# A change to a kernel

A Trainium2 kernel in raw Bass. Each change is traced through the code before it is run; then its result is given, and at the end why.

## The inputs

From the reference program:

~~~python
kernel_name = 'mk_metaformer_d4_conv_nchw256_r4_7f69bf'
~~~

The reference program's inputs, by name, type and shape:

~~~text
x: float32 [16, 64, 16, 16]
L0_conv_memory: float32 [1, 64, 1, 16]
L0_conv_W_qkv: float32 [384, 64]
L0_conv_W_out: float32 [64, 128]
L0_conv_b_out: float32 [64]
L0_conv_ln_g: float32 [64]
L0_conv_ln_b: float32 [64]
L0_ffn_router_w: float32 [8, 64]
L0_ffn_w1: float32 [8, 682, 64]
L0_ffn_w2: float32 [8, 64, 682]
L0_ffn_w3: float32 [8, 682, 64]
L1_conv_q1_w: float32 [32, 32]
L1_conv_q1_b: float32 [32]
L1_conv_q2_w: float32 [32, 32]
L1_conv_q2_b: float32 [32]
L1_conv_k1_w: float32 [32, 32]
L1_conv_k1_b: float32 [32]
L1_conv_k2_w: float32 [32, 32]
L1_conv_k2_b: float32 [32]
L1_conv_v1_w: float32 [32, 32]
L1_conv_v1_b: float32 [32]
L1_conv_v2_w: float32 [32, 32]
L1_conv_v2_b: float32 [32]
L1_conv_proj1_w: float32 [32, 32]
L1_conv_proj1_b: float32 [32]
L1_conv_proj2_w: float32 [32, 32]
L1_conv_proj2_b: float32 [32]
L1_conv_logit_scale: float32 [8, 1, 1]
L1_conv_mlp_w1: float32 [32, 2]
L1_conv_mlp_b1: float32 [32]
L1_conv_mlp_w2: float32 [8, 32]
L1_ffn_gate_w: float32 [64, 8]
L1_ffn_gate_b: float32 [8]
L1_ffn_W1: float32 [8, 64, 128]
L1_ffn_b1: float32 [8, 128]
L1_ffn_W2: float32 [8, 128, 64]
L1_ffn_b2: float32 [8, 64]
L2_conv_W: float32 [64, 64]
L2_conv_bias: float32 [64]
L2_ffn_Wg: float32 [64, 8]
L2_ffn_bg: float32 [8]
L2_ffn_W1: float32 [8, 64, 256]
L2_ffn_b1: float32 [8, 256]
L2_ffn_W2: float32 [8, 256, 64]
L2_ffn_b2: float32 [8, 64]
L3_conv_W: float32 [64, 64, 3, 3]
L3_ffn_router_w: float32 [8, 64]
L3_ffn_w1: float32 [8, 64, 64]
L3_ffn_b1: float32 [8, 64]
L3_ffn_w2: float32 [8, 64, 64]
L3_ffn_b2: float32 [8, 64]
~~~

## The kernel

This version passes the check below. Parts that the changes do not touch are left out, as marked.

~~~python
from contextlib import ExitStack
import numpy as np
import concourse.bass as bass
from concourse import mybir
F32 = mybir.dt.float32
F16 = mybir.dt.float16
BF16 = mybir.dt.bfloat16
ALU = mybir.AluOpType
ACT = mybir.ActivationFunctionType
AX = mybir.AxisListType
P = 128
C = 64
KC = C + 1
B = 16
SIDE = 16
N = SIDE * SIDE
T = B * N
NT = T // P
TPG = 4
GROUPS = NT // TPG
GTOK = TPG * P
BANK = 512
E = 8
HEADS0, DH0, MEM = 8, 16, 16
# ... lines 25 to 30 stand in the diff
REL = 2 * SIDE - 1
PADS = SIDE + 2
TOKEN_SCALE, WEIGHT_SCALE = 1024.0, 64.0
UNSCALE = 1.0 / (TOKEN_SCALE * WEIGHT_SCALE)
STAGE = 512
KG = 72
PARTS_AT = (0, 32, 64)
class Chain:
    def __init__(self, sem):
        self.sem, self.eng, self.base, self.k, self.i, self.per = sem, None, 0, 0, None, 0
    def on(self, eng):
        self.eng = eng
        return self
# ... lines 44 to 49 left out
    def link(self, ins):
        ins.then_inc(self.sem, 1)
        self.k += 1
        at = self.base + self.k
        if self.i is None:
            self.base, self.k = at, 0
        self.eng.wait_ge(self.sem, at if self.i is None else self.i * self.per + at)
def metaformer(nc, x, ident, wt_rank, selector_d, L0, F0, L1, F1, L2, F2, L3, F3, out, stop_after=99):
    ctx = ExitStack()
    with ctx:
        def sb(name, shape, dt=F32):
            return ctx.enter_context(nc.sbuf_tensor(name + "_sb", shape, dt))
        def sem(name):
            return ctx.enter_context(nc.semaphore(name))
        ps = ctx.enter_context(nc.psum_tensor("ps", [P, 8, BANK], F32))
        x_tok = sb("x_tok", [P, NT, C])
        xn_tok = sb("xn_tok", [P, NT, C])
        xn_ch = sb("xn_ch", [KC, T])
        idn = sb("idn", [P, P])
        idn16 = sb("idn16", [P, P], F16)
        rank = sb("rank", [P, E])
        sq = sb("sq", [P, NT, C])
        st = sb("st", [P, 4, NT])
        neg_half = sb("neg_half", [P, 1])
        rt = sb("rt", [P, 6, NT, E])
        rs = sb("rs", [P, 6, NT])
        HIDDEN0 = 4 * PAIR0 * P
        w16 = sb("w16", [P, 2, 2 * HIDDEN0], F16)
        w_stage = sb("w_stage", [P, 4 * STAGE])
        w2 = sb("w2", [P, 4 * PAIR0 * C])
        x16 = sb("x16", [P, T], F16)
        b1_col = sb("b1_col", [P, E * H_L2 // P])
        b2_rows = sb("b2_rows", [KG, C])
        b2_rest = sb("b2_rest", [KG, C])
        b2_parts = sb("b2_parts", [KG, 3, C], BF16)
        router_w = sb("router_w", [P, E])
        router16 = sb("router16", [P, 2, E], F16)
        router_b = sb("router_b", [P, E])
        selector = sb("selector", [KG, E + E // 2, P], BF16)
        gate_parts = sb("gate_parts", [P, NT, KG], BF16)
# ... lines 90 to 96 stand in the diff
        loaded = {k: sem(f"loaded_{k}") for k in ("x", "const", "l0", "f", "l1", "l2", "l3", "bias")}
        want = dict.fromkeys(loaded, 0)
        stored = sem("stored")
        def load(eng, key, dst, src):
            eng.dma_start(dst, src).then_inc(loaded[key], 16)
            want[key] += 16
        s_centred, s_squared = sem("norm_centred"), sem("norm_squared")
# ... lines 104 to 108 left out
        def norm_stage(eps, stacked=False):
# ... lines 110 to 114 left out
            halves = [slice(h * NT // 2, (h + 1) * NT // 2) for h in range(2)]
            def wide(v, s):
                return v.unsqueeze(2).broadcast_to((P, s.stop - s.start, C))
            with nc.Block() as block:
                if n0 == 0:
                    @block.sync
                    def _(sp):
                        load(sp, "x", x_tok[:, :, :], x)
                        load(sp, "const", idn[:, :], ident)
                        load(sp, "const", rank[:, :], wt_rank)
                @block.vector
                def _(dve):
# ... lines 127 to 130 left out
                    for s in halves:
                        c.link(nc.vector.tensor_reduce(st[:, 0, s], x_tok[:, s, :], AX.X, ALU.add, negate=True))
                        c.link(nc.vector.tensor_scalar(st[:, 0, s], st[:, 0, s], 1.0 / C, None, ALU.mult))
                        nc.vector.tensor_tensor(xn_tok[:, s, :], x_tok[:, s, :], wide(st[:, 0, s], s),
                                                ALU.add).then_inc(s_centred, 1)
                    for h, s in enumerate(halves):
                        dve.wait_ge(s_squared, 2 * n0 + h + 1)
                        c.link(nc.vector.tensor_reduce(st[:, 1, s], sq[:, s, :], AX.X, ALU.add))
                        nc.vector.tensor_scalar(st[:, 2, s], st[:, 1, s], 1.0 / C, float(eps),
                                                ALU.mult, ALU.add).then_inc(s_var, 1)
# ... lines 141 to 155 left out
                def _(act):
                    for h, s in enumerate(halves):
                        act.wait_ge(s_centred, 2 * n0 + h + 1)
                        nc.scalar.activation(sq[:, s, :], xn_tok[:, s, :], ACT.Square).then_inc(s_squared, 1)
# ... lines 160 to 188 left out
        def linear_attention():
# ... lines 190 to 225 left out
            with nc.Block() as block:
# ... lines 227 to 233 left out
                def _(act):
# ... lines 235 to 237 left out
                    nc.scalar.copy(v_mem[:, :], ps[0:MEM, 4, 128:128 + HID0]).then_inc(mem_kv, 1)
                    with act.Fori(0, GROUPS) as g:
                        nc.scalar.copy(x_grp[:, :], xn_ch[:, bass.ds(g * GTOK, GTOK)]).then_inc(x_copied, 1)
                        act.wait_ge(qv_ps, g + 1)
                        nc.scalar.copy(v_tok[:, :, :], v_ps).then_inc(v_copied, 1)
# ... lines 243 to 255 left out
                        nc.scalar.copy(q_ch[:, :], ps[:, 7, :]).then_inc(qt_copied, 1)
# ... lines 257 to 309 left out
                def _(pool):
                    with pool.Fori(0, GROUPS) as g:
                        pool.wait_ge(y_var, g + 1)
                        nc.gpsimd.tensor_tensor(y_st[:, 3, :], y_st[:, 2, :],
                                                neg_half[:, :].broadcast_to((P, TPG)), ALU.pow).then_inc(y_rstd, 1)
                @block.vector
                def _(dve):
# ... lines 317 to 320 left out
                    with dve.Fori(0, GROUPS) as g:
# ... lines 322 to 328 left out
                        nc.vector.tensor_tensor(nk_max[:, :, 1], nk_max[:, :, 0],
                                                nk_mem[:, :].broadcast_to((HID0, 2)), ALU.min).then_inc(k_max, 1)
                        dve.wait_ge(qv_ps, g + 1)
                        c.link(nc.vector.tensor_reduce(q_st[:, 0, :, :], q_ps, AX.X, ALU.max))
                        nc.vector.tensor_tensor(q_tok[:, :, :, :], q_ps,
                                                q_st[:, 0, :, :].unsqueeze(3).broadcast_to((P, TPG, HEADS0, DH0)),
                                                ALU.subtract).then_inc(q_shifted, 1)
# ... lines 336 to 362 left out
                        nc.vector.tensor_tensor(y, y, wide4(y_st[:, 0, :]), ALU.add).then_inc(y_sq_in, 1)
                        dve.wait_ge(y_sq, g + 1)
                        c.link(nc.vector.tensor_reduce(y_st[:, 1, :], y2, AX.X, ALU.add))
                        nc.vector.tensor_scalar(y_st[:, 2, :], y_st[:, 1, :], 1.0 / C, 1e-5,
                                                ALU.mult, ALU.add).then_inc(y_var, 1)
# ... lines 368 to 382 left out
        at = dict.fromkeys(("phase", "tiles", "acts", "muls", "selects", "chunks", "small"), 0)
# ... lines 384 to 392 left out
        def split_weights(chunks, engines):
            sp, act, dve = engines
            n0 = at["chunks"]
            if sp is not None:
                for n, (src, _) in enumerate(chunks):
                    m = n0 + n
                    width = src.shape[1]
                    if m >= 4:
                        sp.wait_ge(w_split, m - 3)
                    for half in range(2):
                        sp.dma_start(w_stage[half * C:(half + 1) * C, m % 4 * STAGE:m % 4 * STAGE + width],
                                     src).then_inc(w_loaded[m % 4], 16)
# ... lines 405 to 411 left out
            if dve is not None:
                for n, (src, col) in enumerate(chunks):
# ... lines 414 to 416 left out
                    nc.vector.scalar_tensor_tensor(w16[:, 1, col:col + width],
                                                   w_stage[:, m % 4 * STAGE:m % 4 * STAGE + width], WEIGHT_SCALE,
                                                   w16[:, 0, col:col + width], ALU.mult,
                                                   ALU.subtract).then_inc(w_split, 1)
# ... lines 421 to 427 left out
        def experts(tiles, func, swiglu, gating, F, add_tokens=False):
# ... lines 429 to 467 left out
            with nc.Block() as block:
                @block.tensor
                def _(pe):
# ... lines 471 to 482 left out
                    def hidden(i, k):
# ... lines 484 to 486 left out
                        col = tiles[j][0]
# ... lines 488 to 502 left out
                    def gate(i, k):
# ... lines 504 to 509 left out
                        nc.tensor.matmul(ps[:, bank, :], selector[:, tiles[j][2], :],
                                         gate_t[:, bass.ds(g * GTOK, GTOK)], start=True, stop=True).then_inc(gate_ps, 1)
                    def step(i, k):
                        hidden(i, k)
                        if (tile := tile_of(k, i, -1)) is not None:
                            j, count, g = tile
                            if j == 0 and group_of(k, i, J + 1) is not None:
                                pe.wait_ge(y_copied, g + GROUPS * p0)
                                pe.sem_inc(y_bank_free, 1)
# ... lines 519 to 525 left out
                            last = nc.tensor.matmul(ps[half * C:(half + 1) * C, Y, :],
                                                    w2[:, tiles[j][1]:tiles[j][1] + C], hid[:, j % 4, :],
                                                    start=(j < (2 if swiglu else 1)), stop=(j >= J - 2),
                                                    skip_group_check=True)
# ... lines 530 to 544 left out
                def _(act):
                    act.wait_ge(exp_in, p0 + 1)
                    nc.scalar.activation(rt[:, 1, :, :], rt[:, 1, :, :], ACT.Exp).then_inc(exp_done, 1)
# ... lines 548 to 551 left out
                    def step(i, k):
                        if (tile := tile_of(k, i, 0)) is not None:
                            j, count, g = tile
                            if swiglu and new_select[j]:
                                act.wait_ge(gate_ps, g * SPG + (gp0 + select_no[j] + 1))
                                nc.scalar.copy(gate_sb[:, select_no[j] % 3, :], ps[:, GATE, :]).then_inc(gate_copied, 1)
# ... lines 558 to 561 left out
                        if (g := group_of(k, i, Y_COPY)) is not None:
                            act.wait_ge(y_ps, g + (GROUPS * p0 + 1))
                            nc.scalar.copy(y_sb[:, :], ps[:, Y, :]).then_inc(y_copied, 1)
# ... lines 565 to 567 left out
                def _(dve):
# ... lines 569 to 581 left out
                    nc.vector.tensor_tensor(ex, logits, wide(mx), ALU.subtract).then_inc(exp_in, 1)
# ... lines 583 to 621 left out
                    def step(i, k):
# ... lines 623 to 635 left out
                        if (g := group_of(k, i, Y_ADD)) is not None:
# ... lines 637 to 639 left out
                            for half in range(2):
                                nc.vector.tensor_tensor(xg, xg, yt[:, :, half, :], ALU.add).then_inc(added, 1)
# ... lines 642 to 683 left out
        def relative_bias():
# ... lines 685 to 689 left out
            b_ps, b_hid, b_ps2, b_sig, b_tab, b_dram = (sem(f"bias_{n}") for n in ("ps", "hid", "ps2", "sig", "tab", "dram"))
            cuts = [(0, BANK), (BANK, REL * REL)]
            with nc.Block() as block:
                @block.sync
                def _(sp):
                    for dst, src in ((tab, L1["tab"]), (m1, L1["m1"]), (m2, L1["m2"])):
                        load(sp, "bias", dst[:, :], src)
                    sp.wait_ge(b_tab, 1)
# ... lines 698 to 701 left out
                    sp.wait_ge(b_dram, 16 * SIDE)
                    for i in range(SIDE):
                        r0 = i % (SIDE // 2) * SIDE
                        load(sp, "l1", rel_bias[r0:r0 + SIDE, i // (SIDE // 2), :, :],
                             bands[:, :, SIDE - 1 - i:REL - i, :].rearrange("j h k l -> j h (k l)"))
                @block.tensor
                def _(pe):
# ... lines 709 to 713 left out
                    for k, (a, b) in enumerate(cuts):
                        last = nc.tensor.matmul(ps[0:HEADS1, 2 + k, 0:b - a], m2[:, :], hid[:, a:b], start=True, stop=True)
                    last.then_inc(b_ps2, 1)
                @block.scalar
                def _(act):
# ... lines 719 to 723 left out
                    for k, (a, b) in enumerate(cuts):
                        last = nc.scalar.activation(table[:, a:b], ps[0:HEADS1, 2 + k, 0:b - a], ACT.Sigmoid)
                    last.then_inc(b_sig, 1)
                @block.vector
                def _(dve):
                    dve.wait_ge(b_sig, 1)
                    nc.vector.tensor_scalar(table[:, :], table[:, :], -16.0, None, ALU.mult).then_inc(b_tab, 1)
        def attention():
            qkv_w = sbl("qkv_w", [KC, 3 * C])
            proj_w = sbl("proj_w", [KC, C])
# ... lines 734 to 751 stand in the diff
            setup, w_ready, sums_inverted = sem("l1_setup"), sem("l1_w_ready"), sem("l1_sums_inverted")
            rooted, inverted = sem("l1_rooted"), sem("l1_inverted")
            split, turned, t_copied = sem("l1_split"), sem("l1_turned"), sem("l1_t_copied")
            with nc.Block() as block:
                @block.sync
                def _(sp):
                    load(sp, "l1", qkv_w[:, :], L1["qkv_w"])
                    load(sp, "l1", proj_w[:, :], L1["proj_w"])
# ... lines 760 to 766 stand in the diff
                    with act.Fori(0, GROUPS) as g:
                        nc.scalar.copy(x_grp[:, :], xn_ch[:, bass.ds(g * GTOK, GTOK)]).then_inc(x_copied, 1)
                        act.wait_ge(qkv_ps, g + 1)
                        nc.scalar.copy(qk[:, bass.ds(g * TPG, TPG), :], ps[:, 0:TPG, 0:2 * C])
                        nc.scalar.copy(vals[:, bass.ds(g * TPG, TPG), :, 0:DH1],
                                       ps[:, 0:TPG, 2 * C:3 * C].rearrange("p t (h d) -> p t h d", d=DH1))
                        nc.scalar.activation(sq_qk[:, :, :], ps[:, 0:TPG, 0:2 * C], ACT.Square).then_inc(qk_sq, 1)
# ... lines 774 to 784 left out
                def _(dve):
                    dve.wait_ge(loaded["l1"], want["l1"])
                    for n in range(3):
                        w = qkv_w[0:C, n * C:(n + 1) * C]
                        nc.vector.tensor_tensor(w, w, idn[0:C, 0:C], ALU.add).then_inc(w_ready, 1)
                    with dve.Fori(0, GROUPS) as g:
                        dve.wait_ge(qk_sq, g + 1)
                        nc.vector.tensor_reduce(norm[:, 0, bass.ds(g * TPG, TPG), :],
                                                sq_qk[:, :, :].rearrange("p t (h d) -> p t h d", d=DH1),
                                                AX.X, ALU.add).then_inc(sums, 1)
            with nc.Block() as block:
                @block.vector
                def _(dve):
# ... lines 798 to 800 left out
                    sq_ = scale[:, 0:HEADS1]
                    dve.wait_ge(setup, 1)
                    nc.vector.tensor_scalar(sq_, sq_, float(np.log(np.float32(1.0 / 0.01))), None, ALU.min).then_inc(setup, 1)
                    dve.wait_ge(rooted, 2)
                    c.link(nc.vector.tensor_scalar(sq_, sq_, -1.0, None, ALU.mult))
                    c.link(nc.vector.reciprocal(y, y))
                    c.link(nc.vector.tensor_tensor(t, y, y, ALU.mult))
                    c.link(nc.vector.tensor_tensor(t, t, ss, ALU.mult))
                    c.link(nc.vector.tensor_scalar(t, t, -0.5, 1.5, ALU.mult, ALU.add))
                    c.link(nc.vector.tensor_tensor(y, y, t, ALU.mult))
                    c.link(nc.vector.tensor_tensor(y, y, scale[:, :].unsqueeze(1).broadcast_to((P, NT, 2 * HEADS1)),
                                                   ALU.mult))
                @block.scalar
                def _(act):
# ... lines 815 to 817 left out
                    nc.scalar.activation(scale[:, 0:HEADS1], scale[:, 0:HEADS1], ACT.Exp).then_inc(rooted, 1)
            with nc.Block() as block:
                @block.vector
                def _(dve):
                    c = dve_chain.on(dve)
                    qk5 = low[:, :, :].rearrange("p t (w h d) -> p t w h d", w=2, d=DH1)
                    with dve.Fori(0, GROUPS) as g:
                        c.loop(g, 5)
                        c.link(nc.vector.tensor_tensor(
                            low[:, :, :].rearrange("p t (h d) -> p t h d", d=DH1),
                            qk[:, bass.ds(g * TPG, TPG), :].rearrange("p t (h d) -> p t h d", d=DH1),
                            norm[:, 1, bass.ds(g * TPG, TPG), :].unsqueeze(3).broadcast_to((P, TPG, 2 * HEADS1, DH1)),
                            ALU.mult))
# ... lines 831 to 842 stand in the diff
                def _(pe):
                    pe.sem_inc(turned, 1)
                    with pe.Fori(0, GROUPS) as g:
                        pe.wait_ge(split, g + 1)
                        pe.wait_ge(t_copied, g + 1)
                        for b in range(2):
                            for w in range(2):
                                for s in range(2):
                                    for j in range(2):
# ... lines 852 to 858 stand in the diff
                def _(act):
                    nc.scalar.copy(idn16[:, :], idn[:, :]).then_inc(t_copied, 1)
                    with act.Fori(0, GROUPS) as g:
                        act.wait_ge(turned, g + 2)
                        for b in range(2):
                            last = nc.scalar.copy(qk_t[:, bass.ds(2 * g + b, 1), :].rearrange("p a n -> p (a n)"),
                                                  ps[:, b, :].bitcast(F16))
                        last.then_inc(t_copied, 1)
            fetched = [sem("l1_fetched_even"), sem("l1_fetched_odd")]
# ... lines 868 to 873 stand in the diff
            STEP = 2 * UPI
# ... lines 875 to 883 stand in the diff
                    return None
                return i * STEP + n if not isinstance(i, int) else STEP * i + n, n % UPI
            def image(k, i, off):
                if (k - off) % UPI:
                    return None
                r = (k - off) // UPI
# ... lines 890 to 896 stand in the diff
                    step(0, k)
                with eng.Fori(1, last) as i:
                    for k in range(STEP):
                        step(i, k)
                for k in range(STEP + O_ADD):
                    step(last, k)
            with nc.Block() as block:
# ... lines 904 to 909 stand in the diff
                    fetch(1, 1)
# ... lines 911 to 916 stand in the diff
                    def scores(k, i):
                        if (unit := units(k, i, AHEAD)) is None:
                            return
# ... lines 920 to 926 stand in the diff
                                ps[:, (k + AHEAD) % SB, a * N:(a + 1) * N],
                                qk_b[r:r + 32, q, 0, a, nt, :],
                                qk_b[r:r + 32, q, 1, a, :, :].rearrange("p j n -> p (j n)"),
                                start=True, stop=True)
# ... lines 931 to 951 stand in the diff
                                for m in range(2):
# ... lines 953 to 969 stand in the diff
                        scores(k, 0)
                    stream(pe, step)
                @block.scalar
                def _(act):
                    def step(i, k):
                        if (unit := units(k, i, 0)) is not None:
                            act.wait_ge(shifted, unit[0] + 1)
                            for a in range(2):
                                last = nc.scalar.activation(prob[:, k % SB, a, :], prob[:, k % SB, a, :], ACT.Exp,
                                                            bias=nmax[:, k % SB, a:a + 1], scale=-1.0)
# ... lines 980 to 989 stand in the diff
                    c = dve_chain.on(dve)
                    def step(i, k):
                        if (unit := units(k, i, 0)) is not None:
                            nt, hp = unit[1] // 4, unit[1] % 4
                            dve.wait_ge(s_ps, unit[0] + 1)
                            dve.sem_inc(scores_seen, 1)
                            for a in range(2):
                                last = nc.vector.tensor_tensor_reduce(
                                    out=prob[:, k % SB, a, :], in0=ps[:, k % SB, a * N:(a + 1) * N],
                                    in1=rel_bias[:, nt, hp + 4 * a, :], scale=1.0, scalar=3e38,
                                    op0=ALU.add, op1=ALU.min, accum_out=nmax[:, k % SB, a:a + 1])
# ... lines 1001 to 1018 stand in the diff
            x_one = sbl("x2_one", [KC, GTOK])
            x_zero = sbl("x2_zero", [KC, GTOK])
            x_sq = sbl("x2_sq", [KC, GTOK])
            ones = sbl("x2_ones", [KC, P])
            tx = sbl("tx", [P, TPG, C])
            norm_p = sbl("norm_p", [P, TPG])
            dots = sbl("dots", [P, TPG, N])
            inv = sbl("inv_norm", [P, TPG, N])
            copied, tx_ps, nrm_ps, dot_ps, relu_d, tx_copied, sim, o_ps, ones_set = (
                sem(f"l2_{n}") for n in ("copied", "tx_ps", "nrm_ps", "dot_ps", "relu", "tx_copied", "sim", "o_ps", "ones_set"))
            with nc.Block() as block:
                @block.sync
                def _(sp):
                    load(sp, "l2", map_w[:, :], L2)
                @block.scalar
                def _(act):
                    nc.scalar.activation(x_zero[C:KC, :], xn_ch[C:KC, 0:GTOK], ACT.Copy, scale=0.0)
                    with act.Fori(0, GROUPS) as g:
                        xg = xn_ch[:, bass.ds(g * GTOK, GTOK)]
                        nc.scalar.copy(x_one[:, :], xg)
                        nc.scalar.copy(x_zero[0:C, :], xn_ch[0:C, bass.ds(g * GTOK, GTOK)])
                        nc.scalar.activation(x_sq[:, :], xg, ACT.Square).then_inc(copied, 1)
                        act.wait_ge(tx_ps, g + 1)
                        nc.scalar.copy(tx[:, :, :], ps[:, 6, 0:TPG * C].rearrange("p (t c) -> p t c", t=TPG)).then_inc(tx_copied, 1)
                        act.wait_ge(dot_ps, g + 1)
                        nc.scalar.activation(dots[:, :, :], ps[:, 0:2, :].rearrange("p b (t n) -> p (b t) n", n=N),
                                             ACT.Relu).then_inc(relu_d, 1)
                @block.tensor
                def _(pe):
                    pe.wait_ge(loaded["l2"], want["l2"])
                    pe.wait_ge(ones_set, 1)
                    with pe.Fori(0, GROUPS) as g:
# ... lines 1051 to 1074 left out
                        last.then_inc(o_ps, 1)
                @block.vector
                def _(dve):
# ... lines 1078 to 1080 left out
                    with dve.Fori(0, GROUPS) as g:
# ... lines 1082 to 1092 left out
                        dve.wait_ge(o_ps, g + 1)
# ... lines 1094 to 1097 left out
        def convolution():
# ... lines 1099 to 1103 left out
            signed, filled, o_ps, w_ready, added = (
                sem(f"l3_{n}") for n in ("signed", "filled", "o_ps", "w_ready", "added"))
            with nc.Block() as block:
# ... lines 1107 to 1110 left out
                def _(act):
# ... lines 1112 to 1114 left out
                    with act.Fori(0, B // 2) as i:
                        for q in range(2):
                            act.wait_ge(o_ps, 2 * i + q + 1)
                            src = xn_ch[0:C, bass.ds(i * (2 * N) + q * N, N)].rearrange("c (i j) -> c i j", j=SIDE)
# ... lines 1119 to 1121 left out
                            nc.scalar.copy(img[C:P, q, 1, 0:SIDE, :SIDE - 1], src[:, :, 1:]).then_inc(filled, 1)
                @block.tensor
                def _(pe):
                    pe.sem_inc(o_ps, 2)
                    pe.wait_ge(w_ready, 1)
                    with pe.Fori(0, B // 2) as i:
                        for q in range(2):
# ... lines 1129 to 1137 left out
                            last.then_inc(o_ps, 1)
                @block.vector
                def _(dve):
                    c = dve_chain.on(dve)
                    dve.sem_inc(added, 2)
# ... lines 1143 to 1147 left out
                    nc.vector.tensor_tensor(cw[:, :, :], sign[:, :, :], clip[:, :, :], ALU.add).then_inc(w_ready, 1)
                    with dve.Fori(0, B // 2) as i:
                        for q in range(2):
                            dve.wait_ge(o_ps, 2 * i + q + 3)
                            xb = x_tok[:, bass.ds(4 * i + 2 * q, 2), :]
                            nc.vector.tensor_tensor(xb, xb, ps[:, q, 0:2 * C].rearrange("p (t c) -> p t c", t=2),
                                                    ALU.add).then_inc(added, 1)
# ... lines 1155 to 1164 left out
        def sbl(name, shape, dt=F32):
            return local[-1].enter_context(nc.sbuf_tensor(f"{name}_stage{len(local)}", shape, dt))
# ... lines 1167 to 1170 left out
        def constants():
            sel32 = ones_.rearrange("k (s p) -> k s p", p=P)
            with nc.Block() as block:
                @block.sync
                def _(sp):
                    sp.dma_start(sel32, selector_d).then_inc(sel_loaded, 16)
# ... lines 1177 to 1211 left out
            stage(lambda: experts(gelu_tiles(H_L2), ACT.Gelu, False, "two", F2))
# ... lines 1213 to 1220 left out
        with nc.Block() as block:
            @block.sync
            def _(sp):
                sp.dma_start(out, x_tok[:, :, :]).then_inc(stored, 16)
                sp.wait_ge(stored, 16)
                for key, s in loaded.items():
                    if want[key]:
                        sp.wait_ge(s, want[key])
def layouts(a):
# ... lines 1230 to 1248 left out
    d["l0_rows"] = np.stack([a["L0_conv_b_out"], a["L0_conv_ln_g"], a["L0_conv_ln_b"]])
    selector = np.zeros((KG, E + E // 2, P), f)
# ... lines 1251 to 1255 left out
    def up(w):
        out = np.zeros((C, 4 * PAIR0 * P), f)
        for pair in range(E // 2):
            at = pair * PAIR0 * P
            for s in range(2):
                w_t = w[2 * pair + s].T
# ... lines 1262 to 1264 left out
    down = np.zeros((P, 4 * PAIR0 * C), f)
    for pair in range(E // 2):
        at = pair * PAIR0 * C
        for s in range(2):
            w_t = a["L0_ffn_w2"][2 * pair + s].T
            down[s * C:s * C + TAIL0, at:at + C] = w_t[FULL0 * P:]
            for n in range(FULL0):
                c0 = at + (1 + s * FULL0 + n) * C
                down[:, c0:c0 + C] = w_t[n * P:(n + 1) * P]
    d["f0_w1"], d["f0_w3"], d["f0_w2"] = up(a["L0_ffn_w1"]), up(a["L0_ffn_w3"]), down
    d["f0_router"], d["f0_router_b"] = a["L0_ffn_router_w"].T, np.zeros((1, E), f)
    def side_by_side(w):
        return w.transpose(1, 0, 2).reshape(w.shape[1], -1)
    def qkv(n):
# ... lines 1279 to 1285 stand in the diff
    tab = np.stack([gh, gw]) * f(3.2)
    tab = (np.sign(tab) * (f(1) - np.exp(-np.abs(tab)))).reshape(2, -1)
    d["l1_tab"] = np.concatenate([tab, np.ones((1, REL * REL), f)])[:, ::-1]
    d["l1_m1"] = rows(a["L1_conv_mlp_w1"].T, a["L1_conv_mlp_b1"])
    d["l1_m2"] = a["L1_conv_mlp_w2"].T
    def gelu_experts(n, w1, b1, w2, b2, router, router_b):
        d[f"f{n}_w1"] = side_by_side(w1)
        d[f"f{n}_b1"] = b1.reshape(-1, P).T
        d[f"f{n}_w2"] = side_by_side(w2.reshape(-1, P, C))
        d[f"f{n}_b2"] = np.zeros((KG, C), f)
# ... lines 1296 to 1300 left out
    gelu_experts(3, a["L3_ffn_w1"], a["L3_ffn_b1"], a["L3_ffn_w2"], a["L3_ffn_b2"], a["L3_ffn_router_w"].T,
                 np.zeros(E, f))
    d["l2_map"] = rows(a["L2_conv_W"].T, a["L2_conv_bias"])
    w = a["L3_conv_W"].transpose(1, 2, 3, 0)
    conv = np.zeros((P, 5, C), f)
# ... lines 1306 to 1308 left out
    return {k: np.ascontiguousarray(v) for k, v in d.items()}
def build(nc, d, out, scratch):
    metaformer(
# ... lines 1312 to 1314 left out
        dict(qkv_w=d["l1_qkv"], proj_w=d["l1_proj"], scale=d["l1_scale"], tab=d["l1_tab"],
# ... lines 1316 to 1334 left out
~~~

## The check

Each version is built for the chip and then run in the instruction-level simulator with its race detector on. The run must end, and the outputs must be finite and agree with the reference within bounds. A version can fail by a data race, a semaphore race, a deadlock, NaN or inf, wrong values, a read of memory that it has not written, or a refusal by the build. The simulator fills memory that was never written with NaN and refuses most reads of bytes that still belong to an earlier tile.

## Change 1, to the kernel above

~~~diff
--- before.py
+++ after.py
@@ -25,6 +25,7 @@
 HID0 = HEADS0 * DH0
 HEADS1, DH1 = 8, 8
 VW = DH1 + 1
+VPAD = 32
 H_L0, H_L1, H_L2, H_L3 = 682, 128, 256, 64
 FULL0, TAIL0 = H_L0 // P, H_L0 % P
 PAIR0 = 2 * FULL0 + 1
@@ -90,7 +91,6 @@
         gate_t = sb("gate_t", [KG, T], BF16)
         idn_bf = sb("idn_bf", [P, P], BF16)
         rel_bias = sb("rel_bias", [P, 2, HEADS1, N])
-        vals = sb("vals", [P, NT, HEADS1, VW])
         dve_chain = Chain(sem("dve_chain"))
         act_chain = Chain(sem("act_chain"))
         pool_chain = Chain(sem("pool_chain"))
@@ -734,18 +734,22 @@
             scale = sbl("scale", [P, 2 * HEADS1])
             x_grp = sbl("x1_grp", [KC, GTOK])
             qk = sbl("qk", [P, NT, 2 * C])
+            vals = sbl("vals", [P, NT, HEADS1, VPAD])
+            o_heads = sbl("o_heads", [P, GTOK])
             QK_T = B * 8 * P
             flat = w16[:, :, :].rearrange("p a n -> p (a n)")
             qk_t = flat[:, 0:QK_T].rearrange("p (b n) -> p b n", b=B)
             norm = flat[:, QK_T:QK_T + 12 * NT * HEADS1].bitcast(F32).rearrange(
                 "p (k t h) -> p k t h", k=3, t=NT)
-            parts = sbl("parts", [P, 1, TPG, 2, HEADS1, 4, DH1], F16)
-            low = sbl("low", [P, TPG, 2 * C])
-            qk_b = sbl("qk_b", [P, 2, 2, 2, 2, P], F16)
-            prob = sbl("prob", [P, 4, 2, N])
+            parts = x16[:, 0:T // 2].rearrange("p (t w h a d) -> p t w h a d", t=TPG, w=2, h=HEADS1, a=4)
+            qk_b = x16[:, T // 2:].rearrange("p (q w s j n) -> p q w s j n", q=2, w=2, s=2, j=2)
+            prob = sq[:, :, :].rearrange("p t c -> p (t c)").rearrange("p (b a n) -> p b a n", b=4, a=2)
+            prob_t = w_stage[:, :].rearrange("p (b n) -> p b n", b=4)
+            low = o_heads[:, :].rearrange("p (t c) -> p t c", t=TPG)
+            val_b = rt[:, 0:4, :, :].rearrange("p k t e -> p (k t e)").rearrange(
+                "p (q m h v) -> p q m h v", q=2, m=2, v=VPAD)
             nmax = sbl("nmax", [P, 4, 2])
-            prob_t = sbl("prob_t", [P, 2, 4 * P])
-            inv_sum = sbl("inv_sum", [P, 2, HEADS1])
+            inv_sum = sbl("inv_sum", [P, 2 * HEADS1])
             o_tok = sbl("o_tok", [P, 2, HEADS1, DH1])
             o_ch = sbl("o_ch", [KC, N])
             x_copied, qkv_ps, qkv_copied, qk_sq, sums = (sem(f"l1_{n}") for n in ("x_copied", "qkv_ps", "qkv_copied", "qk_sq", "sums"))
@@ -760,7 +764,8 @@
                     load(sp, "l1", scale[:, :], L1["scale"].unsqueeze(0).broadcast_to((P, 2 * HEADS1)))
                 @block.gpsimd
                 def _(pool):
-                    pool_chain.on(pool).link(nc.gpsimd.memset(vals[:, :, :, DH1:VW], 1.0))
+                    nc.gpsimd.memset(vals[:, :, :, DH1:VW], 1.0)
+                    pool_chain.on(pool).link(nc.gpsimd.memset(vals[:, :, :, VW:], 0.0))
                     nc.gpsimd.memset(o_ch[C:KC, :], 1.0)
                 @block.scalar
                 def _(act):
@@ -831,12 +836,12 @@
                         dve.wait_ge(turned, g + 1)
                         for w in range(2):
                             src = qk5[:, :, w, :, :]
-                            c.link(nc.vector.tensor_copy(parts[:, 0, :, w, :, 0, :], src))
+                            c.link(nc.vector.tensor_copy(parts[:, :, w, :, 0, :], src))
                             hi, lo = (2, 1) if w == 0 else (1, 2)
-                            nc.vector.tensor_copy(parts[:, 0, :, w, :, hi, :], parts[:, 0, :, w, :, 0, :])
-                            c.link(nc.vector.tensor_tensor(parts[:, 0, :, w, :, lo, :], src,
-                                                           parts[:, 0, :, w, :, 0, :], ALU.subtract))
-                            last = nc.vector.tensor_copy(parts[:, 0, :, w, :, 3, :], parts[:, 0, :, w, :, lo, :])
+                            nc.vector.tensor_copy(parts[:, :, w, :, hi, :], parts[:, :, w, :, 0, :])
+                            c.link(nc.vector.tensor_tensor(parts[:, :, w, :, lo, :], src,
+                                                           parts[:, :, w, :, 0, :], ALU.subtract))
+                            last = nc.vector.tensor_copy(parts[:, :, w, :, 3, :], parts[:, :, w, :, lo, :])
                         last.then_inc(split, 1)
                     c.end(GROUPS)
                 @block.tensor
@@ -852,7 +857,7 @@
                                         n = (w * 2 + s) * 2 + j
                                         last = nc.tensor.transpose(
                                             ps[:, b, n * (P // 2):(n + 1) * (P // 2)].bitcast(F16),
-                                            parts[:, 0, 2 * b + j, w, 4 * s:4 * s + 4, :, :].rearrange("p h a d -> p (h a d)"),
+                                            parts[:, 2 * b + j, w, 4 * s:4 * s + 4, :, :].rearrange("p h a d -> p (h a d)"),
                                             idn16[:, :])
                         last.then_inc(turned, 1)
                 @block.scalar
@@ -868,6 +873,7 @@
             s_ps, shifted, exped = sem("l1_s_ps"), sem("l1_shifted"), sem("l1_exped")
             pt_ps, pt_dve, pt_act, o_ps = sem("l1_pt_ps"), sem("l1_pt_dve"), sem("l1_pt_act"), sem("l1_o_ps")
             o_ready, ot_ps, ot_copied, out_ps = (sem(f"l1_{n}") for n in ("o_ready", "ot_ps", "ot_copied", "out_ps"))
+            heads_copied, view_ps, out_added = sem("l1_heads_copied"), sem("l1_view_ps"), sem("l1_out_added")
             scores_seen, outputs_seen = sem("l1_scores_seen"), sem("l1_outputs_seen")
             UPI = HEADS1
             UNITS = B * UPI
@@ -875,9 +881,13 @@
             AHEAD = 3
             SB = 4
             LAG = 2
-            o_view = ps[:, 6, 0:2 * HEADS1 * VW].rearrange("p (t h v) -> p t h v", t=2, v=VW)
-            o_turned = ps[0:C, 7, 0:N]
-            o_out = ps[:, 7, N:N + 2 * C].rearrange("p (t c) -> p t c", t=2)
+            pick = idn[:, :].rearrange("p (s v) -> p s v", v=VPAD)[:, :, 0:VW]
+            def o_view(q):
+                return ps[:, 6 + q, 0:2 * HEADS1 * VW].rearrange("p (h v) -> p h v", v=VW)
+            def o_turned(q):
+                return ps[0:C, 6 + q, N:2 * N]
+            def o_out(q):
+                return ps[:, 6 + q, 0:2 * C].rearrange("p (t c) -> p t c", t=2)
             def units(k, i, lag):
                 n = k + lag
                 if isinstance(i, int) and not 0 <= STEP * i + n < UNITS:
@@ -890,7 +900,9 @@
                 if isinstance(i, int) and not 0 <= 2 * i + r < B:
                     return None
                 return i * 2 + r if not isinstance(i, int) else 2 * i + r
-            O_DONE, O_NORM, O_TURN, O_COPY, O_PROJ, O_ADD = UPI - 1 + LAG, 11, 12, 14, 15, 17
+            O_HEADS, O_NORM, O_ADD = 13, 15, 19
+            O_VIEW, O_TURN, O_PROJ = 12, 14, 16
+            O_COPY = 17
             def stream(eng, step, start=0):
                 last = B // 2 - 1
                 for k in range(start, STEP):
@@ -904,6 +916,9 @@
                 @block.sync
                 def _(sp):
                     def fetch(b, q):
+                        sp.dma_start(val_b[:, q, :, :, :].rearrange("p m h v -> p (m h v)"),
+                                     vals[:, bass.ds(b * 2, 2), :, :].rearrange("p m h v -> p (m h v)")
+                                     ).then_inc(fetched[q], 16)
                         sp.dma_start(qk_b[:, q, :, :, :, :].rearrange("p w s j n -> p (w s j n)"),
                                      qk_t[:, bass.ds(b, 1), :].rearrange("p a n -> p (a n)")).then_inc(fetched[q], 16)
                     fetch(0, 0)
@@ -911,6 +926,7 @@
                     with sp.Fori(1, B // 2) as i:
                         for q in range(2):
                             sp.wait_ge(s_ps, i * STEP + (q * UPI - UPI))
+                            sp.wait_ge(o_ps, 2 * i + (q - 1))
                             fetch(i * 2 + q, q)
                 @block.tensor
                 def _(pe):
@@ -920,7 +936,7 @@
                         nt, hp = unit[1] // 4, unit[1] % 4
                         q = (k + AHEAD) // UPI % 2
                         if unit[1] == 0:
-                            pe.wait_ge(fetched[q], (i + (k + AHEAD) // STEP) * 16 + 16)
+                            pe.wait_ge(fetched[q], (i + (k + AHEAD) // STEP) * 32 + 32)
                         for a in range(2):
                             r = 32 * hp
                             last = nc.tensor.matmul(
@@ -931,21 +947,8 @@
                         last.then_inc(s_ps, 1)
                     def step(i, k):
                         scores(k, i)
-                        if (unit := units(k, i, -LAG)) is not None:
-                            n = k - LAG
-                            nt, hp = unit[1] // 4, unit[1] % 4
-                            if unit[1] == 0 and image(k, i, O_DONE + 1) is not None:
-                                pe.wait_ge(o_ready, image(k, i, O_DONE + 1) + 1)
-                            pe.wait_ge(pt_act if n % 2 else pt_dve, i * (STEP // 2) + (n // 2 + 1))
-                            for a in range(2):
-                                h = hp + 4 * a
-                                for m in range(2):
-                                    v = vals[:, bass.ds(i * 4 + 2 * (n // UPI) + m, 1), h, :].rearrange("p a v -> p (a v)")
-                                    last = nc.tensor.matmul(o_view[:, nt, h, :],
-                                                            prob_t[:, n % 2, (2 * a + m) * P:(2 * a + m + 1) * P],
-                                                            v, start=(m == 0), stop=(m == 1))
-                            if unit[1] == UPI - 1:
-                                last.then_inc(o_ps, 1)
+                        if units(k, i, -LAG) is not None:
+                            pe.wait_ge(pt_act if k % 2 else pt_dve, i * (STEP // 2) + ((k - LAG) // 2 + 1))
                         if (unit := units(k, i, 0)) is not None:
                             pe.wait_ge(exped, unit[0] + 1)
                             for a in range(2):
@@ -953,17 +956,42 @@
                                     last = nc.tensor.transpose(ps[:, 4 + k % 2, (2 * a + m) * P:(2 * a + m + 1) * P],
                                                                prob[:, k % SB, a, m * P:(m + 1) * P], idn[:, :])
                             last.then_inc(pt_ps, 1)
+                        if (unit := units(k, i, -LAG)) is not None:
+                            n = k - LAG
+                            nt, hp, q = unit[1] // 4, unit[1] % 4, n // UPI % 2
+                            if unit[1] == 0 and (b := image(k, i, 2 * UPI + LAG)) is not None:
+                                pe.wait_ge(out_added, b + 1)
+                            for m in range(2):
+                                for a in range(2):
+                                    r = VPAD * (2 * (hp % 2) + a)
+                                    col = (2 * nt + hp // 2) * P
+                                    last = nc.tensor.matmul(ps[r:r + VPAD, 6 + q, col:col + P],
+                                                            val_b[:, q, m, hp + 4 * a, :],
+                                                            prob_t[:, n % 4, (2 * a + m) * P:(2 * a + m + 1) * P],
+                                                            start=(m == 0), stop=(m == 1), skip_group_check=True)
+                            if unit[1] == UPI - 1:
+                                last.then_inc(o_ps, 1)
+                        if (b := image(k, i, O_VIEW)) is not None:
+                            q = (k - O_VIEW) // UPI % 2
+                            pe.wait_ge(heads_copied, b + 1)
+                            pe.sem_inc(outputs_seen, 1)
+                            for n in range(4):
+                                last = nc.tensor.matmul(ps[:, 6 + q, n * 4 * VW:(n + 1) * 4 * VW],
+                                                        o_heads[:, n * P:(n + 1) * P], pick, start=True, stop=True)
+                            last.then_inc(view_ps, 1)
                         if (b := image(k, i, O_TURN)) is not None:
+                            q = (k - O_TURN) // UPI % 2
                             pe.wait_ge(o_ready, b + 1)
                             pe.sem_inc(outputs_seen, 1)
                             for j in range(2):
-                                last = nc.tensor.transpose(o_turned[:, j * P:(j + 1) * P],
+                                last = nc.tensor.transpose(o_turned(q)[:, j * P:(j + 1) * P],
                                                            o_tok[:, j, :, :].rearrange("p h d -> p (h d)"), idn[:, :])
                             last.then_inc(ot_ps, 1)
                         if (b := image(k, i, O_PROJ)) is not None:
+                            q = (k - O_PROJ) // UPI % 2
                             pe.wait_ge(ot_copied, b + 1)
                             for j in range(2):
-                                last = nc.tensor.matmul(o_out[:, j, :], o_ch[:, j * P:(j + 1) * P],
+                                last = nc.tensor.matmul(o_out(q)[:, j, :], o_ch[:, j * P:(j + 1) * P],
                                                         proj_w[:, :], start=True, stop=True)
                             last.then_inc(out_ps, 1)
                     for k in range(-AHEAD, 0):
@@ -980,10 +1008,10 @@
                             last.then_inc(exped, 1)
                         if (unit := units(k, i, -2)) is not None and k % 2:
                             act.wait_ge(pt_ps, unit[0] + 1)
-                            nc.scalar.copy(prob_t[:, k % 2, :], ps[:, 4 + k % 2, :]).then_inc(pt_act, 1)
+                            nc.scalar.copy(prob_t[:, (k - 2) % 4, :], ps[:, 4 + k % 2, :]).then_inc(pt_act, 1)
                         if (b := image(k, i, O_COPY)) is not None:
                             act.wait_ge(ot_ps, b + 1)
-                            nc.scalar.copy(o_ch[0:C, :], o_turned).then_inc(ot_copied, 1)
+                            nc.scalar.copy(o_ch[0:C, :], o_turned((k - O_COPY) // UPI % 2)).then_inc(ot_copied, 1)
                     stream(act, step)
                 @block.vector
                 def _(dve):
@@ -1001,18 +1029,23 @@
                             last.then_inc(shifted, 1)
                         if (unit := units(k, i, -2)) is not None and k % 2 == 0:
                             dve.wait_ge(pt_ps, unit[0] + 1)
-                            nc.vector.tensor_copy(prob_t[:, k % 2, :], ps[:, 4 + k % 2, :]).then_inc(pt_dve, 1)
+                            nc.vector.tensor_copy(prob_t[:, (k - 2) % 4, :], ps[:, 4 + k % 2, :]).then_inc(pt_dve, 1)
+                        if (b := image(k, i, O_HEADS)) is not None:
+                            dve.wait_ge(o_ps, b + 1)
+                            nc.vector.tensor_copy(o_heads[:, :], ps[:, 6 + (k - O_HEADS) // UPI % 2, :]
+                                                  ).then_inc(heads_copied, 1)
                         if (b := image(k, i, O_NORM)) is not None:
-                            dve.wait_ge(o_ps, b + 1)
-                            nc.vector.reciprocal(inv_sum[:, :, :], o_view[:, :, :, DH1]).then_inc(sums_inverted, 1)
+                            view = o_view((k - O_NORM) // UPI % 2)
+                            dve.wait_ge(view_ps, b + 1)
+                            nc.vector.reciprocal(inv_sum[:, :], view[:, :, DH1]).then_inc(sums_inverted, 1)
                             dve.wait_ge(sums_inverted, b + 1)
-                            nc.vector.tensor_tensor(o_tok[:, :, :, :], o_view[:, :, :, 0:DH1],
-                                                    inv_sum[:, :, :].unsqueeze(3).broadcast_to((P, 2, HEADS1, DH1)),
+                            nc.vector.tensor_tensor(o_tok[:, :, :, :].rearrange("p t h d -> p (t h) d"), view[:, :, 0:DH1],
+                                                    inv_sum[:, :].unsqueeze(2).broadcast_to((P, 2 * HEADS1, DH1)),
                                                     ALU.mult).then_inc(o_ready, 1)
                         if (b := image(k, i, O_ADD)) is not None:
                             dve.wait_ge(out_ps, b + 1)
                             xb = x_tok[:, bass.ds(b * 2, 2), :]
-                            nc.vector.tensor_tensor(xb, xb, o_out, ALU.add)
+                            nc.vector.tensor_tensor(xb, xb, o_out((k - O_ADD) // UPI % 2), ALU.add).then_inc(out_added, 1)
                     stream(dve, step)
         def similarity():
             map_w = sbl("map_w", [KC, C])
@@ -1279,7 +1312,9 @@
         return rows(diag(a[f"L1_conv_{n}1_w"].T, a[f"L1_conv_{n}2_w"].T),
                     np.concatenate([a[f"L1_conv_{n}1_b"], a[f"L1_conv_{n}2_b"]]))
     d["l1_qkv"] = np.concatenate([qkv("q"), qkv("k"), qkv("v")], 1)
-    d["l1_proj"] = qkv("proj")
+    heads = [2 * c + s + 4 * a_ for c in range(2) for s in range(2) for a_ in range(2)]
+    order = np.concatenate([np.arange(h * DH1, (h + 1) * DH1) for h in heads] + [[C]])
+    d["l1_proj"] = qkv("proj")[order]
     d["l1_scale"] = np.concatenate([a["L1_conv_logit_scale"].reshape(-1), np.ones(HEADS1, f)])
     r = np.arange(-(SIDE - 1), SIDE).astype(f) / f(SIDE - 1 + 1e-8)
     gh, gw = np.meshgrid(r, r, indexing="ij")
~~~

### Trace

1. Hunks in order.
 - `VPAD = 32` added; the global `vals` (9-wide) is removed.
 - Attention buffers: stage-local `vals` is 32-wide and `o_heads` is new. `parts` and `qk_b` become views of `x16`, `prob` of `sq`, `prob_t` (4 slots) of `w_stage`, `low` of `o_heads`, `val_b` of `rt[:, 0:4]`. `inv_sum` is flattened.
 - Pool: one more memset, on the pad columns.
 - `parts` loses its unit dim in the split and in the transposes.
 - New semaphores `heads_copied`, `view_ps`, `out_added`. `pick` is added; `o_view`, `o_turned`, `o_out` become functions of q over banks 6 and 7. The offsets are new.
 - `fetch` gets a second DMA and an `o_ps` wait; the PE wait on `fetched` becomes 32 per trip.
 - PE: the AV product is turned round (values stationary) and placed after the transposes; a VIEW step is added.
 - ACT and DVE: `prob_t` slot is `(k - 2) % 4`; HEADS step, NORM on the view, `out_added`.
 - Host: `l1_proj` rows are permuted.

2. View sizes. `parts`: 4·2·8·4·8 = 2048 = T//2. `qk_b`: 2·2·2·2·128 = 2048, the other half of `x16`. `prob`: 4·2·256 = 2048 = 32·64. `prob_t`: 4·512 = `4 * STAGE`. `low`: 4·128 = 512. `val_b`: 4·32·8 = 1024 = 2·2·8·32, so h = 8. All fit.

3. Space, bytes per partition. Globals: x_tok 8192, xn_tok 8192, xn_ch 16384, idn 512, idn16 256, rank 32, sq 8192, st 512, neg_half 4, rt 6144, rs 768, w16 45056, w_stage 8192, w2 11264, x16 8192, b1_col 64, b2_rows and b2_rest 512, b2_parts 384, routers 96, selector 3072, gate_parts 4608, gate_t 8192, idn_bf 256, rel_bias 16384. The sum is 155460. Stage: qkv_w 768, proj_w 256, scale 64, x_grp 2048, qk 16384, vals 32768, o_heads 2048, nmax 32, inv_sum 64, o_tok 512, o_ch 1024; the sum is 55968. The total is 211428 against about 208 KiB (224 KiB less the 16 KiB descriptor scratch, in the Trainium skill's SBUF page). The margin is about 1,400 bytes. `sq_qk` is named but its definition is left out. It is not among the attention allocations, which are all printed, so it comes from an outer scope; a fresh 2048-byte buffer would overflow, a view of `sq` would not. This stays a small open risk.

4. Do the borrowed buffers hold live data? `x16`, `w_stage`, `rt` and `sq` are seen in the norm and experts code, in other Blocks. `qk_t` and `norm` already sit in `w16`, so no weight split can run ahead during attention. `low` (o_heads) is used in the split Block, `o_heads` in the streaming Block. No live overlap in printed code.

5. Who writes `vals`? ACT writes columns 0:8 by groups, Pool writes 8:9 with 1.0 and 9:32 with 0.0. The columns are disjoint. The fetch DMA reads them in a later Block. All 32 columns are finite, so the identity product later meets no NaN.

6. Fetch counts. Each fetch adds 32 to `fetched[q]`, and PE waits `(i + (k+3)//16)*32 + 32`: 32 at k=-3, 32 at k=5 (q=1), 64 at k=13 (i=0). Two DMAs share the semaphore, but only the full sum is awaited, and the next fetch of that parity comes after `s_ps` has shown the earlier scores done. Reuse of `val_b[q]` by image 2i+q waits `o_ps >= 2i+q-1`, meaning image 2i+q-2 is finished. At i=1, q=0 that is 1; at i=7, q=1 it is 14, image 13. PE matmuls complete in order per the skill's tensor page, so the last increment covers all.
 Could this starve the scores? Image b-2 finishes at its local step 9; image b's scores start at local 13. No cycle.

7. `prob_t` and banks 4, 5. Unit u is copied at step u+2 into slot u%4, and PE reads it at step u+2, now after the transposes of u+2. The next writer of the slot, unit u+4, waits `pt_ps` of u+4, issued at PE step u+4, after the read. With two slots this would race; four close it. The transposes of u+2 overwrite the bank of unit u, and the wait on `pt_act`/`pt_dve` was kept ahead of them: k=2 gives `pt_dve >= 1`; i=3, k=0 gives 24, units 0 to 46 even; the last k=17 gives 64. Negative indices agree: k=0 gives slot 2 on both sides.

8. AV operands. Stationary [128, 32], moving [128, 128], output [32, 128] at partitions 0, 32, 64 or 96: a legal column tile. The loop runs m outside a, so two groups are open together. They lie in different quadrants, since r = 32·(2·(hp%2)+a). A start clears one bank × quadrant; the other column blocks of that quadrant are finished sums. No partial sum is lost. Columns 0 to 511 are filled by (nt, hp//2), so HEADS reads only written bytes.

9. VIEW. `o_heads[:, n*P:(n+1)*P]` is [128, 128], `pick` is [128, 4, 9], and the output has 36 columns: out[token, 9s+v] = o_heads[32s+v, token]. Four products fill 144 columns, which is `o_view`. The output AP is flat 36 while `pick` is 4×9; element counts agree, but whether the builder wants equal shapes is not shown.

10. Head order. View index = 8nt + 4(hp//2) + 2(hp%2) + a, holding head hp+4a. The host list `2 * c + s + 4 * a_` over c, s, a_ is the same order, with `[[C]]` keeping the bias row. `o_tok` as `(t h)` is 16 by 8 and matches.

11. Does PE at VIEW (12) deadlock, waiting for DVE at step 13? DVE 13 needs `s_ps` of unit 13 (PE step 10) and `o_ps` (PE step 9); DVE 12 needs `pt_ps` of unit 10. Done. TURN (14) waits DVE 15: needs `s_ps` of unit 15, issued at PE 12 before VIEW, and `pt_ps` of unit 12, issued before VIEW. PROJ (16) waits ACT 17: needs `shifted` of unit 17, so DVE 17 and `s_ps` from PE 14, `pt_ps` of unit 14 for DVE 16, and `pt_ps` of unit 15 for ACT. AV of image b+2 at 18 waits DVE 19: needs `s_ps` from PE 16, `out_ps` from 16, and `pt_ps` of unit 16. All precede the wait.

12. Trips of `image`. O_ADD=19: i=0 none; i=1, k=3 and 11 give images 0 and 1; last i=7, k=3, 11, 19, 27 give 12 to 15, and the range runs to k=34. O_VIEW=12: i=0, k=12 gives 0; last k=4, 12, 20 give 13 to 15. The `out_added` guard at k=2 and 10 gives b=2i-2 and 2i-1, and the first trip skips it. The q values match: k=3 gives -16//8 = -2, even.

13. Banks 6 and 7 collisions. For one image: AV, `o_ps`, DVE copy, `heads_copied`, VIEW, DVE norm, `o_ready`, transposes into 256:512, ACT copy, `ot_copied`, PROJ into 0:128, DVE add, `out_added`, next AV on that bank. Each hand-over has a semaphore; the other image stays in the other bank. `o_heads` is rewritten only after the next image's `o_ps`, issued at PE local 17, past VIEW. `o_tok` is rewritten after the next `view_ps`, past TURN, and `o_ch` after the next `ot_ps`, past PROJ. The reciprocal to multiply hazard on DVE keeps its `sums_inverted` wait.

14. Weighing. No fault follows from the printed lines. The riskiest new access is the AV product overwriting bank 6+q of image b-2, closed by `pe.wait_ge(out_added, b + 1)`; the reordered read of `prob_t` is closed by the four slots. What remains is build risk: the margin of about 1,400 bytes with `sq_qk` unseen, and the shape of `pick`. The forecast is a pass.

Verdict before the run: it passes the check (chance of passing: 83 in 100).

### Result

The version passed the check.

## Why change 1 passed

A near version failed with a data race:

~~~text
RaceCondition: Serialization hazard (Pool instruction with Q7 core 4 writing SBUF partitions 64-79 then Pool instruction with Q7 core 0 writing SBUF partitions 64-79): the earlier instruction is Pool instruction #23 and engine Pool is only synchronized with Pool instructions through #21 when the current instruction issues; two Q7 cores both reading, or both writing, the same 16 SBUF partitions at the same time can corrupt data and hang the Pool engine (seen on trn2 hardware). Make the Pool engine wait for the earlier instruction's completion before it issues the current one.
Earlier instruction:
[cut]
~~~

From that version to this one (the hunks that bear on the fault; 7 others are left out):

~~~diff
--- before.py
+++ after.py
@@ -766,5 +766,5 @@
                 def _(pool):
                     nc.gpsimd.memset(vals[:, :, :, DH1:VW], 1.0)
-                    nc.gpsimd.memset(vals[:, :, :, VW:], 0.0)
+                    pool_chain.on(pool).link(nc.gpsimd.memset(vals[:, :, :, VW:], 0.0))
                     nc.gpsimd.memset(o_ch[C:KC, :], 1.0)
                 @block.scalar
~~~

Pool is where it could most easily have broken. `memset(vals[:, :, :, VW:], 0.0)` starts at partition 0, so core 4 writes partitions 64-79. `memset(o_ch[C:KC, :], 1.0)` starts at partition 64, so core 0 serves those same partitions.

The message supplies the deciding rule: Q7 cores count from the operand's start, and two of them must not write the same 16 partitions unordered. The GPSIMD page adds that consecutive Pool instructions are no barrier.

The near version linked neither `vals` memset. Its message, core 4 then core 0 on 64-79 with Pool synchronized only through #21, fits #23 being the zero memset (likely; buffers are not named).

This version wraps that memset in `pool_chain.on(pool).link(...)`, whose `self.eng.wait_ge` holds Pool until it completes. The unlinked 1.0 memset has the same start and core map; each core does its shares in order, so the one wait covers both. The kernel before the change was protected by the link on its only `vals` memset.

Seven other hunks between the two versions are not printed, and the message reports nothing about them.

On a chip. No chip run of this version is shown, and a pass in the simulator leaves that open.

The trace in hindsight. Forecast right, but the Pool risk was never tested. Step 1 records only "one more memset, on the pad columns" and misses that the link moved. Step 5 checks that columns are disjoint, not which Q7 core serves partitions 64-79 in the `o_ch` memset. Step 4 overstates one thing: it says that `x16` is seen in the norm and experts code, but outside its allocation and the attention diff the printed code never names `x16`. 

Step 7 did close the other real risk: the wait ahead of the transposes and the four slots. Its counts recount correctly, as does step 3's 211428 bytes.

Step 3 left `sq_qk` to an unseen definition, step 4 covers printed code only, and step 9 left the 36 against 4×9 shape open. The pass settles that this version builds and that the builder takes that shape.

To carry over. When a Pool memset is added or a link moves between Pool memsets, list each operand's start partition and check that Pool waits for completion before a differently started operand reaches the same 16 partitions.
